# A change to a kernel

A Trainium2 kernel in Tile for eight cores. Each change is traced through the code before it is run; then its result is given, and at the end why.

## The inputs

From the reference program:

~~~python
kernel_name = 'mk_seq_postln_d1_jaxref_r4_9e5422'
~~~

The reference program's inputs, by name, type and shape, before any split over the cores:

~~~text
L0_attn_x: bfloat16 [4, 1024, 512]
L0_attn_Wq_sem: bfloat16 [512, 512]
L0_attn_Wk_sem: bfloat16 [512, 128]
L0_attn_Wq_geo: bfloat16 [512, 512]
L0_attn_Wk_geo: bfloat16 [512, 128]
L0_attn_Wv: bfloat16 [512, 256]
L0_attn_Wo: bfloat16 [1024, 512]
L0_attn_logit_scale: bfloat16 [16]
L0_ffn_SU_ug: bfloat16 [512]
L0_ffn_SU_dp: bfloat16 [2048]
L0_ffn_Wscale_ug: bfloat16 [4096]
L0_ffn_Wscale_dp: bfloat16 [512]
L0_ffn_W_up: bfloat16 [2048, 512]
L0_ffn_W_gate: bfloat16 [2048, 512]
L0_ffn_W_down: bfloat16 [512, 2048]
~~~

## The kernel

This version passes the check below.

~~~python
import numpy as np
import ml_dtypes
import concourse.bass as bass
import concourse.tile as tile
from concourse import mybir
from contextlib import ExitStack
F32 = mybir.dt.float32
BF = mybir.dt.bfloat16
ACT = mybir.ActivationFunctionType
ALU = mybir.AluOpType
AX = mybir.AxisListType
ALL8 = ("core_a", "core_b", "hbm")
NEG = -1.0e9
def input_shard_spec():
    return {
        "L0_attn_x": (("core_a", "core_b"), None, None),
        "L0_ffn_W_up": (ALL8, None),
        "L0_ffn_W_gate": (ALL8, None),
        "L0_ffn_W_down": (ALL8, None),
        "L0_ffn_Wscale_dp": (ALL8,),
    }
def _bf(a):
    return np.ascontiguousarray(np.asarray(a, np.float32).astype(ml_dtypes.bfloat16))
C_ID, C_H, C_HN, C_DS, C_M4, C_M8, C_M2, C_VM, C_END = 0, 128, 256, 384, 400, 404, 412, 414, 478
T_C, T_K, T_QR, T_M, T_LM, T_END = 0, 432, 560, 1584, 1632, 2144
def _tables():
    t = {}
    inv = 1.0 / 10000.0 ** (np.arange(0, 32, 2, dtype=np.float64) / 32)
    h1 = np.array([[1.0]])
    for _ in range(7):
        h1 = np.block([[h1, h1], [h1, -h1]])
    p = np.arange(128)
    c = np.zeros((128, C_END))
    c[:, C_ID : C_ID + 128] = np.eye(128)
    c[:, C_H : C_H + 128] = h1
    c[:, C_HN : C_HN + 128] = -h1
    c[p, C_DS + p % 16] = 1
    c[p, C_M4 + p // 32] = 1
    c[p, C_M8 + p // 16] = 1
    c[p, C_M2 + p // 64] = 1
    for j in range(8):
        c[p, C_VM + 8 * j + (2 * j + p // 64) % 8] = 1
    t["const"] = _bf(c)
    tri = np.where(p[None, :] <= p[:, None], 0.0, NEG)
    tb, ab = [], []
    for h in range(2):
        rem = [384 * h + 128 * j for j in range(3)] + [384 * (1 - h) + 128 * j for j in range(3)]
        loc = [768 + 128 * h, 768 + 128 * (1 - h)]
        m = np.zeros((128, T_END))
        cw = np.zeros((128, 6, 2, 33))
        for j, base in enumerate(rem):
            a = (base + p)[:, None] * inv[None, :]
            for b in range(2):
                sl = slice(64 * b, 64 * b + 64)
                cw[sl, j, b, 0:16] = np.cos(a[sl]) / 64
                cw[sl, j, b, 16:32] = np.sin(a[sl]) / 64
                cw[sl, j, b, 32] = 1 / 64
        m[:, 0:396] = cw.reshape(128, 396)
        m[:, 428] = 1 / 256
        k = []
        for base in loc:
            a = (base + p)[:, None] * inv[None, :]
            cc, ss = np.cos(a), np.sin(a)
            k.append(np.concatenate([cc, cc, -ss, ss], 1))
        m[:, T_K : T_K + 128] = np.stack(k, 1).reshape(128, 128)
        own = np.concatenate([384 * h + np.arange(384), loc[0] + p])
        ang = own[None, :] * inv[p % 16][:, None]
        m[:, T_QR : T_QR + 512] = np.cos(ang)
        m[:, T_QR + 512 : T_QR + 1024] = np.sin(ang)
        blk_end = np.concatenate([[s + 63, s + 127] for s in rem])
        a_ = np.ones((128, 4))
        b_ = np.zeros((128, 2))
        mk = np.zeros((128, 4, 12))
        for j, base in enumerate(rem[:3] + loc[:1]):
            pos = base + p
            mk[:, j] = np.where(blk_end[None, :] <= pos[:, None], 0.0, NEG)
            none = pos < 63
            a_[none, j] = 0.0
            if j == 0:
                b_[none] = [1 / 268.0, 256 / 268.0]
        m[:, T_M : T_M + 48] = mk.reshape(128, 48)
        m[:, T_LM : T_LM + 512] = np.concatenate([tri, np.full((128, 128), NEG if h == 0 else 0.0)] * 2, 1)
        tb.append(m)
        ab.append(np.concatenate([a_, b_], 1))
    t["tab"] = _bf(np.stack(tb))
    t["abtab"] = np.ascontiguousarray(np.stack(ab).astype(np.float32))
    return t
def kernel(tc, ins, outs):
    nc = tc.nc
    out = outs[0]
    tabs = {k: nc.inline_tensor(v, name="tb_" + k) for k, v in _tables().items()}
    V, S, G, PE, SY = nc.vector, nc.scalar, nc.gpsimd, nc.tensor, nc.sync
    pid = SY.partition_id()
    half = SY.snap(pid % 2)
    x_in = ins["L0_attn_x"]
    with ExitStack() as es:
        cst = es.enter_context(tc.sbuf_pool(name="cst", bufs=1))
        wk2 = es.enter_context(tc.sbuf_pool(name="wk2", bufs=2))
        ovp = es.enter_context(tc.sbuf_pool(name="ovp", bufs=1))
        psf = es.enter_context(tc.psum_pool(name="psf", bufs=5))
        psl = es.enter_context(tc.psum_pool(name="psl", bufs=3))
        def ps():
            return psf.tile([128, 512], F32, name="f")
        def pl_():
            return psl.tile([128, 512], F32, name="l")
        def pt():
            return ps()[:].bitcast(BF)
        def ptl():
            return pl_()[:].bitcast(BF)
        K = 1024
        OFF = dict(
            oall=0, wqs=0, qg=8 * K, ra=12 * K, rb=14 * K, wqG=16 * K, wT=20 * K, wkg=24 * K, wks=25 * K, wv=26 * K, z=28 * K,
            hB=32 * K, om=36 * K, bf0=32 * K, bf1=36 * K,
            hA=40 * K, wus=44 * K, wgs=46 * K, selS=48 * K, selG=49 * K, selA=50 * K,
        )
        def sb(shape, dt, name):
            if name in OFF:
                return ovp.tile(shape, dt, name=name, offset=OFF[name])
            return cst.tile(shape, dt, name=name)
        ET = mybir.EngineType
        es.enter_context(tc.manual_schedule(engines={ET.PE, ET.DVE, ET.Activation, ET.Pool}))
        const = sb([128, C_END], BF, "const")
        wus = sb([128, 2, 512], BF, "wus")
        wgs = sb([128, 2, 512], BF, "wgs")
        vec = sb([128, 16], BF, "vec")
        xa = sb([128, 8, 512], BF, "xa")
        xv = x_in[0]
        wkg = sb([128, 4, 128], BF, "wkg")
        wks = sb([128, 4, 128], BF, "wks")
        wv = sb([128, 4, 256], BF, "wv")
        tab = sb([128, T_END], BF, "tab")
        wqs = sb([128, 2, 4, 512], BF, "wqs")
        lsb = sb([128, 16], BF, "lsb")
        wds = sb([64, 16, 128], BF, "wds")
        abtab = sb([128, 6], F32, "abtab")
        wo = sb([128, 8, 512], BF, "wo")
        wsc = ins["L0_ffn_Wscale_ug"]
        def ldx(dst, start, n):
            SY.dma_start(out=dst, in_=xv[bass.ds(start, n * 128), :].rearrange("(j p) d -> p j d", p=128))
        def ldt(a, b):
            SY.dma_start(out=tab[:, a:b], in_=tabs["tab"][bass.ds(half, 1), :, a:b].rearrange("a p n -> p (a n)"))
        gpid = G.partition_id()
        ldx(xa[:, 3:4, :], half * 128 + 768, 1)
        S.dma_start(out=const[:], in_=tabs["const"][:, :])
        for nm, dst in (("L0_attn_Wk_geo", wkg), ("L0_attn_Wk_sem", wks), ("L0_attn_Wv", wv)):
            S.dma_start(out=dst[:], in_=ins[nm][:, :].rearrange("(p c) n -> p c n", c=4))
        ldx(xa[:, 7:8, :], half * (-128) + 896, 1)
        ldx(xa[:, 0:3, :], half * 384, 3)
        ldt(0, T_QR)
        ldx(xa[:, 4:7, :], half * (-384) + 384, 3)
        G.dma_start(out=lsb[:], in_=ins["L0_attn_logit_scale"][:].partition_broadcast(128))
        for u in range(2):
            G.dma_start(
                out=vec[:, 2 * u : 2 * u + 2], in_=wsc[bass.ds(gpid * 256 + 2048 * u, 256)].rearrange("(t p) -> p t", p=128)
            )
        G.dma_start(out=vec[:, 4:6], in_=ins["L0_ffn_SU_dp"][bass.ds(gpid * 256, 256)].rearrange("(t p) -> p t", p=128))
        G.dma_start(out=vec[:, 6:10], in_=ins["L0_ffn_SU_ug"][:].rearrange("(t p) -> p t", p=128))
        SY.dma_start(out=wqs[:, 1], in_=ins["L0_attn_Wq_geo"][:, :].rearrange("(p c) n -> p c n", c=4))
        ldt(T_QR, T_LM)
        SY.dma_start(out=wus[:], in_=ins["L0_ffn_W_up"][:, :].rearrange("(t p) n -> p t n", p=128))
        SY.dma_start(out=wgs[:], in_=ins["L0_ffn_W_gate"][:, :].rearrange("(t p) n -> p t n", p=128))
        SY.dma_start(out=wqs[:, 0], in_=ins["L0_attn_Wq_sem"][:, :].rearrange("(p c) n -> p c n", c=4))
        ldt(T_LM, T_END)
        SY.dma_start(out=wo[:], in_=ins["L0_attn_Wo"][:, :].rearrange("(c p) n -> p c n", p=128))
        SY.dma_start(out=wds[:].rearrange("p a n -> p (a n)"), in_=ins["L0_ffn_W_down"][:, :])
        G.dma_start(out=vec[0:64, 10:11], in_=ins["L0_ffn_Wscale_dp"][:].rearrange("(t p) -> p t", p=64))
        SY.dma_start(out=abtab[:], in_=tabs["abtab"][bass.ds(half, 1), :, :].rearrange("a p n -> p (a n)"))
        warm = sb([128, 1], F32, "warm")
        V.memset(warm[:], 0.0)
        S.activation(out=warm[:], in_=warm[:], func=ACT.Exp)
        wz = sb([128, 512], BF, "wz")
        V.memset(wz[:], 0.0)
        kT = sb([128, 4, 2, 256], BF, "kT")
        selA = sb([128, 4, 64], BF, "selA")
        selB = sb([128, 2, 8, 64], BF, "selB")
        V.memset(selA[:], 0.0)
        V.memset(selB[:], 0.0)
        V.memset(kT[:], 0.0)
        p = ps()
        for _ in range(11):
            PE.matmul(p[:], wz[:, 0:128], wz[:], start=True, stop=True)
        ident, hp, hn = (const[:, a : a + 128] for a in (C_ID, C_H, C_HN))
        hm4, hm8, hm2 = const[:, C_M4 : C_M4 + 4], const[:, C_M8 : C_M8 + 8], const[:, C_M2 : C_M2 + 2]
        wug = [sb([128, 8, 1024], BF, f"wug{s}") for s in range(2)]
        wd = sb([128, 8, 1024], BF, "wd")
        ces = ExitStack()
        cc = ces.enter_context(
            tc.collective(replica_groups=[list(range(8))], shared_outs=[wug[0][:], wug[1][:], wd[:]], sems=3)
        )
        selS = sb([128, 4, 4, 32], BF, "selS")
        idg = ident.rearrange("p (g d) -> p g d", g=4)
        G.tensor_copy(selS[:], idg.unsqueeze(2).to_broadcast([128, 4, 4, 32]))
        selG = sb([128, 2, 2, 2, 4, 16], BF, "selG")
        for ch in range(2):
            for s in range(2):
                src = idg[:, 2 * ch : 2 * ch + 2, 16 * s : 16 * s + 16]
                G.tensor_copy(selG[:, ch, s], src.unsqueeze(2).to_broadcast([128, 2, 4, 16]))
        G.tensor_copy(selA[:, :, 0:32], idg)
        for s in range(2):
            G.tensor_copy(selB[:, s, :, 32 + 16 * s : 48 + 16 * s], ident.rearrange("p (h d) -> p h d", h=8))
        lsc = sb([128, 16], F32, "lsc")
        S.activation(out=lsc[:], in_=lsb[:], func=ACT.Exp)
        V.tensor_scalar(out=lsc[:], in0=lsc[:], scalar1=float(1.0 / np.sqrt(32.0)), scalar2=None, op0=ALU.mult)
        def head_scale(mask, n, name):
            tmp = sb([128, 16 // n, n], F32, name + "t")
            V.tensor_tensor(
                out=tmp[:],
                in0=lsc[:].rearrange("p (a n) -> p a n", n=n),
                in1=mask.unsqueeze(1).to_broadcast([128, 16 // n, n]),
                op=ALU.mult,
            )
            r = sb([128, 16 // n], F32, name)
            V.tensor_reduce(out=r[:], in_=tmp[:], axis=AX.X, op=ALU.add)
            return r
        sc4, sc8 = head_scale(hm4, 4, "sc4"), head_scale(hm8, 8, "sc8")
        xT = sb([128, 4, 5, 128], BF, "xT")
        def xpose(slot, tl, eng):
            p = ptl() if slot > 2 else pt()
            for c in range(4):
                PE.transpose(p[:, 128 * c : 128 * c + 128], xa[:, tl, c::4], ident)
            src = p[:, 0:512].rearrange("p (c t) -> p c t", c=4)
            if eng is V:
                V.tensor_copy(xT[:, :, slot, :], src)
            else:
                S.copy(xT[:, :, slot, :], src)
        xpose(3, 3, V)
        xpose(4, 7, S)
        xpose(0, 0, V)
        xpose(1, 1, S)
        xpose(2, 2, V)
        wkx = sb([128, 4, 4, 2, 16], BF, "wkx")
        wkg5 = wkg[:].rearrange("p c (g s d) -> p c g s d", g=4, s=2)
        G.tensor_scalar(out=wkx[:, :, :, 0], in0=wkg5[:, :, :, 1], scalar1=-1.0, scalar2=None, op0=ALU.mult)
        G.tensor_copy(wkx[:, :, :, 1], wkg5[:, :, :, 0])
        knA = sb([128, 8, 2, 64], BF, "knA")
        vn = sb([128, 2, 256], BF, "vn")
        pk, pv_ = pl_(), pl_()
        for i, slot in enumerate((3, 4)):
            for c in range(4):
                PE.matmul(pk[:, 256 * i : 256 * i + 128], xT[:, c, slot, :], wkg[:, c], start=(c == 0), stop=(c == 3))
            for c in range(4):
                PE.matmul(pk[:, 256 * i + 128 : 256 * i + 256], xT[:, c, slot, :], wks[:, c], start=(c == 0), stop=(c == 3))
            for c in range(4):
                PE.matmul(pv_[:, 256 * i : 256 * i + 256], xT[:, c, slot, :], wv[:, c], start=(c == 0), stop=(c == 3))
        pk4 = pk[:].rearrange("p (i k g d) -> p i k g d", i=2, k=2, g=4)
        t1 = sb([128, 2, 4, 32], F32, "t1")
        t2 = sb([128, 2, 4, 32], F32, "t2")
        kt = tab[:, T_K : T_K + 128].rearrange("p (i k d) -> p i k d", i=2, k=2)
        for i in range(2):
            V.tensor_tensor(out=t1[:, i], in0=pk4[:, i, 0], in1=kt[:, i, 0].unsqueeze(1).to_broadcast([128, 4, 32]), op=ALU.mult)
            for s in range(2):
                V.tensor_tensor(
                    out=t2[:, i, :, 16 * s : 16 * s + 16],
                    in0=pk4[:, i, 0, :, 16 - 16 * s : 32 - 16 * s],
                    in1=kt[:, i, 1, 16 * s : 16 * s + 16].unsqueeze(1).to_broadcast([128, 4, 16]),
                    op=ALU.mult,
                )
            S.copy(
                knA[:, 4 * i : 4 * i + 4, :, 0:32],
                pk4[:, i, 1].unsqueeze(2).to_broadcast([128, 4, 2, 32]),
            )
        S.copy(vn[:].rearrange("p i n -> p (i n)"), pv_[:])
        V.tensor_tensor(
            out=knA[:, :, :, 32:64],
            in0=t1[:].rearrange("p i g d -> p (i g) d").unsqueeze(2).to_broadcast([128, 8, 2, 32]),
            in1=t2[:].rearrange("p i g d -> p (i g) d").unsqueeze(2).to_broadcast([128, 8, 2, 32]),
            op=ALU.add,
        )
        z = sb([128, 4, 432], BF, "z")
        for c in range(4):
            p = ps()
            for j in range(6):
                tl = j if j < 3 else j + 1
                PE.matmul(p[:, 66 * j : 66 * j + 66], xa[:, tl, c::4], tab[:, 66 * j : 66 * j + 66], start=True, stop=True)
            PE.matmul(p[:, 396:432], xa[:, 3, c::4], tab[:, 396:432], start=True, stop=False)
            PE.matmul(p[:, 396:432], xa[:, 7, c::4], tab[:, 396:432], start=False, stop=True)
            S.copy(z[:, c], p[:, 0:432])
        zb = z[:, :, 0:396].rearrange("p c (n k) -> p c n k", k=33)
        def zmean(c, n):
            return z[:, c, 32 : 32 + 33 * (n - 1) + 1 : 33]
        wqG = sb([128, 4, 2, 2, 8, 16], BF, "wqG")
        for ch in range(2):
            for s in range(2):
                V.tensor_copy(
                    wqG[:, :, ch, s],
                    wqs[:, 1, :, 256 * ch : 256 * ch + 256].rearrange("p c (h s d) -> p s c h d", h=8, s=2)[:, s],
                )
        p = ptl()
        for i in range(2):
            for g in range(4):
                PE.transpose(
                    p[:, g * 256 + i * 128 : g * 256 + i * 128 + 128],
                    knA[:, 4 * i + g].rearrange("p a b -> p (a b)"),
                    ident,
                )
        xo = xT[:, :, 0:4, :].rearrange("p c t n -> p c (t n)")
        qg = sb([128, 2, 2, 512], BF, "qg")
        qr = sb([128, 2, 2, 512], BF, "qr")
        ra = sb([128, 2, 512], BF, "ra")
        rb = sb([128, 2, 512], BF, "rb")
        cosb, sinb = tab[:, T_QR : T_QR + 512], tab[:, T_QR + 512 : T_QR + 1024]
        def q_geo(ch, s):
            p = ps()
            for c in range(4):
                PE.matmul(p[:], wqG[:, c, ch, s].rearrange("p h d -> p (h d)"), xo[:, c], start=(c == 0), stop=(c == 3))
            S.activation(out=qg[:, s, ch, :], in_=p[:], func=ACT.Copy, scale=sc8[:, ch : ch + 1])
        def rope(ch):
            G.tensor_tensor(out=qr[:, 0, ch], in0=qg[:, 0, ch], in1=cosb, op=ALU.mult)
            V.tensor_tensor(out=qr[:, 1, ch], in0=qg[:, 0, ch], in1=sinb, op=ALU.mult)
            V.tensor_tensor(out=rb[:, ch], in0=qg[:, 1, ch], in1=cosb, op=ALU.mult)
            V.tensor_tensor(out=ra[:, ch], in0=qg[:, 1, ch], in1=sinb, op=ALU.mult)
            V.tensor_tensor(out=qr[:, 1, ch], in0=qr[:, 1, ch], in1=rb[:, ch], op=ALU.add)
            V.tensor_tensor(out=qr[:, 0, ch], in0=qr[:, 0, ch], in1=ra[:, ch], op=ALU.subtract)
        for s in range(2):
            r = slice(64 * s, 64 * s + 64)
            V.tensor_copy(kT[r, :, s, :], p[r, :].rearrange("p (g n) -> p g n", g=4))
        wsu = sb([128, 2], F32, "wsu")
        V.tensor_tensor(out=wsu[:], in0=vec[:, 0:2], in1=vec[:, 4:6], op=ALU.mult)
        sug = sb([128, 4], F32, "sug")
        V.tensor_scalar(out=sug[:], in0=vec[:, 6:10], scalar1=float(512.0**-0.5), scalar2=None, op0=ALU.mult)
        diag = sb([128, 4, 128], BF, "diag")
        for t in range(2):
            V.tensor_scalar(out=diag[:, t], in0=ident, scalar1=wsu[:, t : t + 1], scalar2=None, op0=ALU.mult)
            V.tensor_scalar(out=diag[:, 2 + t], in0=ident, scalar1=vec[:, 2 + t : 3 + t], scalar2=None, op0=ALU.mult)
        q_geo(0, 0)
        pg = ps()
        pgv = pg[:, 0:192].rearrange("p (n f) -> p n f", f=16)
        for c in range(4):
            PE.matmul(pgv, wkg[:, c], zb[:, c, :, 0:16], start=(c == 0), stop=False)
        for c in range(4):
            PE.matmul(pgv, wkx[:, c].rearrange("p g s d -> p (g s d)"), zb[:, c, :, 16:32], start=False, stop=(c == 3))
        pm = ps()
        for c in range(4):
            PE.matmul(pm[:, 0:12], wks[:, c], zmean(c, 12), start=(c == 0), stop=(c == 3))
        for g in range(4):
            for c in range(4):
                for s in range(2):
                    PE.matmul(
                        pm[64 * s : 64 * s + 64, 16 + 16 * g : 16 + 16 * g + 13],
                        wv[:, c, 64 * g : 64 * g + 64],
                        zmean(c, 13),
                        start=False,
                        stop=(c == 3),
                        skip_group_check=True,
                    )
        gsel = sb([128, 12, 16], F32, "gsel")
        V.tensor_tensor(out=gsel[:], in0=pgv, in1=const[:, C_DS : C_DS + 16].unsqueeze(1).to_broadcast([128, 12, 16]), op=ALU.mult)
        kp = sb([128, 2, 12], BF, "kp")
        with nc.allow_low_precision(reason="bf16 keys"):
            V.tensor_reduce(out=kp[:, 1], in_=gsel[:], axis=AX.X, op=ALU.add)
        S.copy(kp[:, 0], pm[:, 0:12])
        q_geo(0, 1)
        pr = ps()
        for g in range(4):
            o = pr[:, 12 * g : 12 * g + 12]
            PE.matmul(o, selS[:, g].rearrange("p h d -> p (h d)"), kp[:, 0], start=True, stop=True)
        for ch in range(2):
            for s in range(2):
                o = pr[:, 48 + 12 * (2 * ch + s) : 60 + 12 * (2 * ch + s)]
                PE.matmul(o, selG[:, ch, s].rearrange("p g h d -> p (g h d)"), kp[:, 1], start=True, stop=True)
        kbS = sb([128, 4, 4, 12], BF, "kbS")
        kbG = sb([128, 4, 8, 12], BF, "kbG")
        for kb, off, mask, n in ((kbS, 0, hm4, 4), (kbG, 48, hm8, 8)):
            V.tensor_tensor(
                out=kb[:],
                in0=pr[:, off : off + 48].rearrange("p (a n) -> p a n", a=4).unsqueeze(2).to_broadcast([128, 4, n, 12]),
                in1=mask.unsqueeze(1).unsqueeze(3).to_broadcast([128, 4, n, 12]),
                op=ALU.mult,
            )
        rope(0)
        vbd = sb([128, 8, 8, 13], BF, "vbd")
        pvv = pm[:, 16:80].rearrange("p (g n) -> p g n", g=4)[:, :, 0:13]
        vm = const[:, C_VM : C_VM + 64].rearrange("p (j h) -> p j h", j=8)
        for jj in range(2):
            V.tensor_tensor(
                out=vbd[:].rearrange("p (g j) h n -> p j g h n", j=2)[:, jj],
                in0=pvv.unsqueeze(2).to_broadcast([128, 4, 8, 13]),
                in1=vm.rearrange("p (g j) h -> p j g h", j=2)[:, jj].unsqueeze(3).to_broadcast([128, 4, 8, 13]),
                op=ALU.mult,
            )
        q_geo(1, 0)
        q_geo(1, 1)
        rope(1)
        wT = sb([128, 4, 2, 2, 128], BF, "wT")
        for c in range(4):
            p = ps()
            for s in range(2):
                for u in range(2):
                    r = 2 * s + u
                    PE.matmul(
                        p[:, 128 * r : 128 * r + 128], (wgs if u else wus)[:, s, 128 * c : 128 * c + 128], diag[:, 2 * u + s], start=True, stop=True
                    )
            dst = wT[:, c].rearrange("p s u n -> p (s u n)")
            if c % 2:
                S.copy(dst, p[:])
            else:
                V.tensor_copy(dst, p[:])
        def had_mm(s, co2):
            p = ps()
            for k in range(2):
                co = 2 * co2 + k
                for ci in range(4):
                    hm = hn if bin(ci & co).count("1") % 2 else hp
                    PE.matmul(
                        p[:, 256 * k : 256 * k + 256],
                        hm,
                        wT[:, ci, s].rearrange("p u n -> p (u n)"),
                        start=(ci == 0),
                        stop=(ci == 3),
                    )
            return p
        wugm = [sb([128, 4, 256], BF, f"wugm{s}") for s in range(2)]
        def had_evac(s, co2, p, eng):
            for k in range(2):
                co = 2 * co2 + k
                src = p[:, 256 * k : 256 * k + 256]
                if eng[k] is S:
                    S.activation(out=wugm[s][:, co, :], in_=src, func=ACT.Copy, scale=sug[:, co : co + 1])
                else:
                    V.tensor_scalar(out=wugm[s][:, co, :], in0=src, scalar1=sug[:, co : co + 1], scalar2=None, op0=ALU.mult)
        def had_send(s):
            cc.remote_dma_broadcast_einops(
                wug[s][:], wugm[s][:].rearrange("p c n -> p (c n)"), remote_sem=cc.sems[s], repeat="R p f -> S p R f"
            )
        qS = sb([128, 4, 512], BF, "qS")
        for g in range(4):
            p = ps()
            for c in range(4):
                PE.matmul(p[:], wqs[:, 0, c, 128 * g : 128 * g + 128], xo[:, c], start=(c == 0), stop=(c == 3))
            S.activation(out=qS[:, g, :], in_=p[:], func=ACT.Copy, scale=sc4[:, g : g + 1])
        qL = sb([128, 8, 128], BF, "qL")
        def local_q(b):
            p = pl_()
            for jj in range(4):
                j = 4 * b + jj
                o = p[:, 128 * jj : 128 * jj + 128]
                a = 2 * (j % 2)
                PE.matmul(o, selA[:, a : a + 2].rearrange("p s k -> p (s k)"), qS[:, j // 2, 384:512], start=True, stop=False)
                a = 2 * (j % 4)
                for s in range(2):
                    PE.matmul(o, selB[:, s, a : a + 2].rearrange("p s k -> p (s k)"), qr[:, s, j // 4, 384:512], start=False, stop=(s == 1))
            S.copy(qL[:, 4 * b : 4 * b + 4].rearrange("p j n -> p (j n)"), p[:])
        def mexp(t):
            return tab[:, T_M + 12 * t : T_M + 12 * t + 12].unsqueeze(1).to_broadcast([128, 16, 12])
        x2 = sb([128, 4, 512], BF, "x2")
        x2T = sb([128, 4, 512], BF, "x2T")
        mhalf = sb([128, 1], F32, "mhalf")
        G.memset(mhalf[:], -0.5)
        def ln_stats(zz, sfx=""):
            st = wk2.tile([128, 6], F32, name="st" + sfx)
            V.bn_stats(st[:], zz)
            mv = wk2.tile([128, 2], F32, name="mv" + sfx)
            V.bn_aggr(mv[:], st[:])
            rs = wk2.tile([128, 1], F32, name="rs" + sfx)
            V.tensor_scalar(out=rs[:], in0=mv[:, 1:2], scalar1=1e-5, scalar2=None, op0=ALU.add)
            G.tensor_tensor(out=rs[:], in0=rs[:], in1=mhalf[:], op=ALU.pow)
            return mv, rs
        def ln_apply(dst, zz, mv, rs):
            V.tensor_scalar(out=dst, in0=zz, scalar1=mv[:, 0:1], scalar2=rs[:, 0:1], op0=ALU.subtract, op1=ALU.mult)
        def ln_apply_act(dst, zz, mv, rs):
            nb = wk2.tile([128, 1], F32, name="nb")
            V.scalar_tensor_tensor(out=nb[:], in0=mv[:, 0:1], scalar=-1.0, in1=rs[:], op0=ALU.mult, op1=ALU.mult)
            S.activation(out=dst, in_=zz, func=ACT.Identity, scale=rs[:, 0:1], bias=nb[:, 0:1])
        def x2_transpose(t, q, eng):
            for c in range(4):
                PE.transpose(q[:, 128 * c : 128 * c + 128], x2[:, t, 128 * c : 128 * c + 128], ident)
            src = q[:, 0:512].rearrange("p (c n) -> p c n", c=4)
            (eng.copy if eng is S else eng.tensor_copy)(x2T[:, :, 128 * t : 128 * t + 128], src)
        def pool_scores(o, t):
            r = slice(128 * t, 128 * t + 128)
            for g in range(4):
                PE.matmul(o[:, 48 * g : 48 * g + 48], qS[:, g, r], kbS[:, g].rearrange("p h n -> p (h n)"), start=(g == 0), stop=False, skip_group_check=True)
            for ch in range(2):
                for s in range(2):
                    PE.matmul(
                        o[:, 96 * ch : 96 * ch + 96],
                        qr[:, s, ch, r],
                        kbG[:, 2 * ch + s].rearrange("p h n -> p (h n)"),
                        start=False,
                        stop=False,
                        skip_group_check=True,
                    )
            PE.matmul(o.rearrange("p (h n) -> p h n", h=16), ident, mexp(t), start=False, stop=True, skip_group_check=True)
        smR = sb([128, 48, 12], F32, "smR")
        mxR = sb([128, 48], F32, "mxR")
        suR = sb([128, 48], F32, "suR")
        ppR = sb([128, 48, 13], BF, "ppR")
        G.memset(ppR[:, 16:48, 12:13], 0.0)
        pTR = sb([104, 6, 128], BF, "pTR")
        smL = sb([128, 16, 12], F32, "smL")
        nm = sb([128, 16], F32, "nm")
        lmask = tab[:, T_LM : T_LM + 512]
        pl = sb([128, 16, 256], BF, "pl")
        lsum = sb([128, 16], F32, "lsum")
        lp = {}
        def pair_mm(hg):
            p = lp[hg] = pl_()
            PE.matmul(p[:], qL[:, hg], kT[:, hg // 2].rearrange("p s n -> p (s n)"), start=True, stop=False)
            PE.matmul(p[:], ident, lmask, start=False, stop=True)
        def pair_max(hg):
            ml = wk2.tile([128, 2], F32, name="ml")
            V.tensor_reduce(out=ml[:], in_=lp[hg][:].rearrange("p (h n) -> p h n", h=2), axis=AX.X, op=ALU.max, negate=True)
            r = slice(2 * hg, 2 * hg + 2)
            V.tensor_tensor(out=nm[:, r], in0=nm[:, r], in1=ml[:], op=ALU.min)
        def pair_exp(hg):
            for s in range(2):
                h = 2 * hg + s
                S.activation(
                    out=pl[:, h, :], in_=lp[hg][:, 256 * s : 256 * s + 256], func=ACT.Exp, bias=nm[:, h : h + 1], accum_out=lsum[:, h : h + 1]
                )
        sdp = sb([64, 1], F32, "sdp")
        V.tensor_scalar(out=sdp[:], in0=vec[0:64, 10:11], scalar1=float(2048.0**-0.5), scalar2=None, op0=ALU.mult)
        ddp = sb([64, 64], BF, "ddp")
        V.tensor_scalar(out=ddp[:], in0=const[0:64, C_ID : C_ID + 64], scalar1=sdp[:, 0:1], scalar2=None, op0=ALU.mult)
        G.tensor_copy(ppR[:, 0:16, 12:13], abtab[:, 5:6].unsqueeze(1).to_broadcast([128, 16, 1]))
        ppL = sb([128, 16, 13], BF, "ppL")
        G.memset(ppL[:, :, 12:13], 0.0)
        hA = sb([128, 16, 384], BF, "hA")
        hB = sb([128, 16, 128], BF, "hB")
        order = [2 * r + s for s in range(2) for r in range(8)]
        def wsl(m, u, c):
            o = 256 * c + 128 * u
            return wug[m % 2][:, m // 2, o : o + 128]
        up = {}
        def up_mm(m):
            pgt, pu = up[m] = ps(), ps()
            for dstp, u in ((pgt, 1), (pu, 0)):
                for c in range(4):
                    PE.matmul(dstp[:, 0:384], wsl(m, u, c), x2T[:, c, 0:384], start=(c == 0), stop=(c == 3))
        def up_act(m):
            pgt, pu = up[m]
            sg = wk2.tile([128, 384], BF, name="sg")
            S.activation(out=sg[:], in_=pgt[:, 0:384], func=ACT.Silu)
            V.tensor_tensor(out=hA[:, m, :], in0=pu[:, 0:384], in1=sg[:], op=ALU.mult)
        sgt = {}
        def up_tanh_act(m):
            sg = sgt[m] = wk2.tile([128, 384], BF, name="sg")
            S.activation(out=sg[:], in_=up[m][0][:, 0:384], func=ACT.Tanh, scale=0.5)
        def up_tanh_dve(m):
            pgt, pu = up[m]
            sg = sgt[m]
            V.scalar_tensor_tensor(out=sg[:], in0=sg[:], scalar=1.0, in1=pgt[:, 0:384], op0=ALU.add, op1=ALU.mult)
            V.scalar_tensor_tensor(out=hA[:, m, :], in0=pu[:, 0:384], scalar=0.5, in1=sg[:], op0=ALU.mult, op1=ALU.mult)
        h0 = had_mm(0, 0)
        had_evac(0, 0, h0, (S, S))
        pA, pB = ps(), ps()
        pool_scores(pA[:, 0:192], 0)
        pool_scores(pA[:, 192:384], 1)
        pool_scores(pB[:, 0:192], 2)
        groups = ((pA, 0, 32), (pB, 32, 16))
        for p, a, n in groups:
            v = p[:, 0 : 12 * n].rearrange("p (h n) -> p h n", n=12)
            V.tensor_reduce(out=mxR[:, a : a + n], in_=v, axis=AX.X, op=ALU.max)
            V.tensor_tensor(out=smR[:, a : a + n], in0=v, in1=mxR[:, a : a + n].unsqueeze(2).to_broadcast([128, n, 12]), op=ALU.subtract)
            S.activation(out=smR[:, a : a + n], in_=smR[:, a : a + n], func=ACT.Exp)
        h0 = had_mm(0, 1)
        had_evac(0, 1, h0, (S, S))
        had_send(0)
        vwo = sb([104, 2, 512], BF, "vwo")
        for a in range(2):
            p = ps()
            for j in range(4):
                PE.matmul(p[0:104, :], vbd[:, 4 * a + j].rearrange("p h n -> p (h n)"), wo[:, 4 * a + j, :], start=(j == 0), stop=(j == 3))
            S.copy(vwo[:, a, :], p[0:104, :])
        qt = pt()
        pos = [ps(), ps(), ps()]
        PE.matmul(pos[0][:], ident, xa[:, 0, :], start=True, stop=False)
        for gi, (_, a, n) in enumerate(groups):
            r = slice(a, a + n)
            k0, k1 = a // 8, (a + n) // 8
            V.tensor_reduce(out=suR[:, r], in_=smR[:, r], axis=AX.X, op=ALU.add)
            V.reciprocal(suR[:, r], suR[:, r])
            V.tensor_tensor(out=ppR[:, r, 0:12], in0=smR[:, r], in1=suR[:, r].unsqueeze(2).to_broadcast([128, n, 12]), op=ALU.mult)
            if a == 0:
                V.tensor_scalar(
                    out=ppR[:, 0:16, 0:12], in0=ppR[:, 0:16, 0:12], scalar1=abtab[:, 0:1], scalar2=abtab[:, 4:5], op0=ALU.mult, op1=ALU.add
                )
            for k in range(k0, k1):
                PE.transpose(qt[0:104, 128 * k : 128 * k + 128], ppR[:, 8 * k : 8 * k + 8].rearrange("p h n -> p (h n)"), ident)
            (V.tensor_copy if gi else S.copy)(pTR[:, k0:k1].rearrange("p a n -> p (a n)"), qt[0:104, 128 * k0 : 128 * k1])
            if gi == 0:
                PE.matmul(pos[1][:], ident, xa[:, 1, :], start=True, stop=False)
                PE.matmul(pos[2][:], ident, xa[:, 2, :], start=True, stop=False)
        for t in range(3):
            for a in range(2):
                PE.matmul(pos[t][:], pTR[:, 2 * t + a, :], vwo[:, a, :], start=False, stop=(a == 1))
        local_q(0)
        ms = [ln_stats(pos[0][:], "0"), ln_stats(pos[1][:], "1")]
        ln_apply_act(x2[:, 0, :], pos[0][:], *ms[0])
        local_q(1)
        pL = pl_()
        pool_scores(pL[:, 0:192], 3)
        vL = pL[:, 0:192].rearrange("p (h n) -> p h n", n=12)
        pair_mm(0)
        ms.append(ln_stats(pos[2][:], "2"))
        ln_apply_act(x2[:, 1, :], pos[1][:], *ms[1])
        x2_transpose(0, pt(), S)
        V.tensor_reduce(out=nm[:], in_=vL, axis=AX.X, op=ALU.max, negate=True)
        ln_apply(x2[:, 2, :], pos[2][:], *ms[2])
        x2_transpose(1, pt(), S)
        S.copy(smL[:], vL)
        x2_transpose(2, pt(), V)
        pair_mm(1)
        pair_max(0)
        pair_exp(0)
        pair_mm(2)
        cc.wait_inc(cc.sems[0], 16, acquire=[wug[0][:]])
        h1 = {}
        def hadamard_1(i):
            h1[0] = had_mm(1, i)
            had_evac(1, i, h1[0], (S, S))
            if i:
                had_send(1)
        aT = sb([128, 8, 128], BF, "aT")
        wdT = sb([128, 16, 64], BF, "wdT")
        bf0 = sb([128, 16, 64], F32, "bf0")
        bf1 = sb([128, 16, 64], F32, "bf1")
        wdm = sb([128, 16, 64], BF, "wdm")
        def wd_transpose(a):
            p = pl_()
            for m in range(8):
                PE.matmul(p[:, 64 * m : 64 * m + 64], wds[:, 8 * a + m, :], ddp[:], start=True, stop=True)
            S.copy(wdT[:, 8 * a : 8 * a + 8, :].rearrange("p a n -> p (a n)"), p[:])
        def wd_hadamard(a):
            p = pl_()
            PE.matmul(p[:], hp, wdT[:, 8 * a : 8 * a + 8, :].rearrange("p a n -> p (a n)"), start=True, stop=True)
            S.copy(bf0[:, 8 * a : 8 * a + 8, :].rearrange("p a n -> p (a n)"), p[:])
        def wd_butterflies():
            cur, nxt = bf0, bf1
            for st in (1, 2, 4, 8):
                dst = wdm if st == 8 else nxt
                iv = cur[:].rearrange("p (b two s) n -> p b two (s n)", two=2, s=st)
                ov = dst[:].rearrange("p (b two s) n -> p b two (s n)", two=2, s=st)
                G.tensor_tensor(out=ov[:, :, 0], in0=iv[:, :, 0], in1=iv[:, :, 1], op=ALU.add)
                G.tensor_tensor(out=ov[:, :, 1], in0=iv[:, :, 0], in1=iv[:, :, 1], op=ALU.subtract)
                cur, nxt = dst, cur
            cc.remote_dma_broadcast_einops(
                wd[:], wdm[:].rearrange("p c n -> p (c n)"), remote_sem=cc.sems[2], repeat="R p f -> S p R f"
            )
        side = {
            0: lambda: hadamard_1(0),
            1: lambda: hadamard_1(1),
            2: lambda: wd_transpose(0),
            3: lambda: wd_transpose(1),
            4: lambda: wd_hadamard(0),
            5: lambda: (wd_hadamard(1), wd_butterflies()),
        }
        for k in range(7):
            j = k + 1
            if k:
                up_tanh_act(order[k - 1])
            pair_max(j)
            if k:
                up_tanh_dve(order[k - 1])
            pair_exp(j)
            up_mm(order[k])
            if k in side:
                side[k]()
            if k < 5:
                pair_mm(k + 3)
        up_tanh_act(order[6])
        up_tanh_dve(order[6])
        exL = sb([128, 16, 12], F32, "exL")
        V.tensor_tensor(out=smL[:], in0=smL[:], in1=nm[:].unsqueeze(2).to_broadcast([128, 16, 12]), op=ALU.add)
        S.activation(out=exL[:], in_=smL[:], func=ACT.Exp)
        su = sb([128, 16], F32, "su")
        V.tensor_reduce(out=su[:], in_=exL[:], axis=AX.X, op=ALU.add)
        V.tensor_tensor(out=su[:], in0=su[:], in1=lsum[:], op=ALU.add)
        ri = sb([128, 16], F32, "ri")
        V.reciprocal(ri[:], su[:])
        V.tensor_tensor(out=ppL[:, :, 0:12], in0=exL[:], in1=ri[:].unsqueeze(2).to_broadcast([128, 16, 12]), op=ALU.mult)
        def norm(g):
            for h in range(4 * g, 4 * g + 4):
                V.tensor_scalar(out=pl[:, h, :], in0=pl[:, h, :], scalar1=ri[:, h : h + 1], scalar2=None, op0=ALU.mult)
        plTs = {}
        def ptrans(g):
            q = ptl()
            qv = q[:].rearrange("p (h i n) -> p h i n", h=4, i=2)
            for h in range(4):
                for i in range(2):
                    PE.transpose(qv[:, h, i], pl[:, 4 * g + h, 128 * i : 128 * i + 128], ident)
            plTs[g] = plT = wk2.tile([128, 4, 2, 128], BF, name="plT")
            (S.copy if g % 2 else V.tensor_copy)(plT[:].rearrange("p h i n -> p (h i n)"), q[:])
        def pvmul(g):
            pa = pl_()
            for s in range(2):
                for i in range(2):
                    PE.matmul(
                        pa[64 * s : 64 * s + 64, 0:256],
                        vn[:, i, 64 * g : 64 * g + 64],
                        plTs[g][:].rearrange("p (a s) i n -> p s i a n", s=2)[:, s, i],
                        start=(i == 0),
                        stop=(i == 1),
                    )
            (V.tensor_copy if g % 2 else S.copy)(aT[:, 2 * g : 2 * g + 2, :].rearrange("p a n -> p (a n)"), pa[:, 0:256])
        pTL = sb([104, 2, 128], BF, "pTL")
        loc = {}
        def ppl_trans():
            q = ptl()
            for a in range(2):
                PE.transpose(q[0:104, 128 * a : 128 * a + 128], ppL[:, 8 * a : 8 * a + 8].rearrange("p h n -> p (h n)"), ident)
            V.tensor_copy(pTL[:].rearrange("p a n -> p (a n)"), q[0:104, 0:256])
        def out_proj():
            p = loc["p"] = pl_()
            PE.matmul(p[:], ident, xa[:, 3, :], start=True, stop=False)
            for a in range(2):
                PE.matmul(p[:], pTL[:, a, :], vwo[:, a, :], start=False, stop=False)
            for j in range(8):
                PE.matmul(p[:], aT[:, j, :], wo[:, j, :], start=False, stop=(j == 7))
        def local_ln():
            mv, rs = ln_stats(loc["p"][:], "3")
            ln_apply(x2[:, 3, :], loc["p"][:], mv, rs)
        steps = {
            7: (lambda: norm(0),),
            8: (lambda: norm(1),),
            9: (lambda: ptrans(0), lambda: norm(2)),
            10: (lambda: pvmul(0), lambda: ptrans(1), lambda: norm(3)),
            11: (lambda: pvmul(1), lambda: ptrans(2)),
            12: (lambda: pvmul(2), lambda: ptrans(3)),
            13: (lambda: pvmul(3), ppl_trans),
            14: (out_proj, local_ln),
        }
        for k in range(7, 16):
            if k == 8:
                cc.wait_inc(cc.sems[1], 16, acquire=[wug[1][:]])
            up_mm(order[k])
            for f in steps.get(k, ()):
                f()
            up_act(order[k])
        x2_transpose(3, ptl(), V)
        cc.wait_inc(cc.sems[2], 16, acquire=[wd[:]])
        ces.close()
        om = sb([128, 4, 512], BF, "om")
        oall = sb([128, 4, 8, 512], BF, "oall")
        c2 = es.enter_context(
            tc.collective(replica_groups=[list(range(8))], shared_outs=[oall[:, t] for t in range(4)], sems=4)
        )
        def up_b():
            for b in range(4):
                pgt, pu = ps(), ps()
                ms = order[4 * b : 4 * b + 4]
                for dstp, u in ((pgt, 1), (pu, 0)):
                    for k, m in enumerate(ms):
                        for c in range(4):
                            PE.matmul(dstp[:, 128 * k : 128 * k + 128], wsl(m, u, c), x2T[:, c, 384:512], start=(c == 0), stop=(c == 3))
                sg = wk2.tile([128, 512], BF, name="sgB")
                S.activation(out=sg[:], in_=pgt[:], func=ACT.Silu)
                V.tensor_tensor(
                    out=hB[:, ms[0] : ms[0] + 7 : 2, :],
                    in0=pu[:].rearrange("p (k n) -> p k n", k=4),
                    in1=sg[:].rearrange("p (k n) -> p k n", k=4),
                    op=ALU.mult,
                )
        def down(t):
            p = pl_()
            if t == 3:
                PE.matmul(p[:], ident, x2[:, t, :], start=True, stop=False)
            for k, m in enumerate(order):
                lh = hA[:, m, 128 * t : 128 * t + 128] if t < 3 else hB[:, m, :]
                PE.matmul(
                    p[:].rearrange("p (r o) -> p r o", r=8),
                    lh,
                    wd[:, :, 64 * m : 64 * m + 64],
                    start=(k == 0 and t < 3),
                    stop=(k == 15),
                )
            if t < 3:
                zz = wk2.tile([128, 512], F32, name="zz")
                V.tensor_tensor(out=zz[:], in0=p[:], in1=x2[:, t, :], op=ALU.add)
                src = zz
            else:
                src = p
            mv, rs = ln_stats(src[:], "o")
            ln_apply(om[:, t, :], src[:], mv, rs)
            c2.remote_dma_broadcast_einops(oall[:, t], om[:, t, :], remote_sem=c2.sems[t], repeat="R p f -> S p R f")
            c2.wait_inc(c2.sems[t], 16, acquire=[oall[:, t]])
            ov = out[:, :, :]
            for h in range(2):
                base = 384 * h + 128 * t if t < 3 else 768 + 128 * h
                src = oall[:, t].rearrange("p (b h) d -> p h b d", h=2)[:, h]
                SY.dma_start(out=ov[:, base : base + 128, :].rearrange("b p d -> p b d"), in_=src)
        down(0)
        down(1)
        down(2)
        up_b()
        down(3)
~~~

## The check

Each version is built for the chip and then run in the instruction-level simulator with its race detector on. The run must end, and the outputs must be finite and agree with the reference within bounds. A version can fail by a data race, a semaphore race, a deadlock, NaN or inf, wrong values, a read of memory that it has not written, or a refusal by the build. The simulator fills memory that was never written with NaN and refuses most reads of bytes that still belong to an earlier tile. Tile gives a tile its slot at its first write; tiles of one tag take their slots in the order in which the code first writes them, while other ready work may be reordered; a deadlock over slots is found when the kernel is built.

## Change 1, to the kernel above

~~~diff
--- before.py
+++ after.py
@@ -110,7 +110,7 @@
         K = 1024
         OFF = dict(
             oall=0, wqs=0, qg=8 * K, ra=12 * K, rb=14 * K, wqG=16 * K, wT=20 * K, wkg=24 * K, wks=25 * K, wv=26 * K, z=28 * K,
-            hB=32 * K, om=36 * K, bf0=32 * K, bf1=36 * K,
+            hB=32 * K, om=36 * K, hb0=32 * K, hb1=36 * K, bf0=32 * K, bf1=36 * K,
             hA=40 * K, wus=44 * K, wgs=46 * K, selS=48 * K, selG=49 * K, selA=50 * K,
         )
         def sb(shape, dt, name):
@@ -146,6 +146,7 @@
             S.dma_start(out=dst[:], in_=ins[nm][:, :].rearrange("(p c) n -> p c n", c=4))
         ldx(xa[:, 7:8, :], half * (-128) + 896, 1)
         ldx(xa[:, 0:3, :], half * 384, 3)
+        SY.dma_start(out=wqs[:, 0], in_=ins["L0_attn_Wq_sem"][:, :].rearrange("(p c) n -> p c n", c=4))
         ldt(0, T_QR)
         ldx(xa[:, 4:7, :], half * (-384) + 384, 3)
         G.dma_start(out=lsb[:], in_=ins["L0_attn_logit_scale"][:].partition_broadcast(128))
@@ -159,7 +160,6 @@
         ldt(T_QR, T_LM)
         SY.dma_start(out=wus[:], in_=ins["L0_ffn_W_up"][:, :].rearrange("(t p) n -> p t n", p=128))
         SY.dma_start(out=wgs[:], in_=ins["L0_ffn_W_gate"][:, :].rearrange("(t p) n -> p t n", p=128))
-        SY.dma_start(out=wqs[:, 0], in_=ins["L0_attn_Wq_sem"][:, :].rearrange("(p c) n -> p c n", c=4))
         ldt(T_LM, T_END)
         SY.dma_start(out=wo[:], in_=ins["L0_attn_Wo"][:, :].rearrange("(c p) n -> p c n", p=128))
         SY.dma_start(out=wds[:].rearrange("p a n -> p (a n)"), in_=ins["L0_ffn_W_down"][:, :])
@@ -266,6 +266,13 @@
             in1=t2[:].rearrange("p i g d -> p (i g) d").unsqueeze(2).to_broadcast([128, 8, 2, 32]),
             op=ALU.add,
         )
+        xo = xT[:, :, 0:4, :].rearrange("p c t n -> p c (t n)")
+        qS = sb([128, 4, 512], BF, "qS")
+        for g in range(4):
+            p = ps()
+            for c in range(4):
+                PE.matmul(p[:], wqs[:, 0, c, 128 * g : 128 * g + 128], xo[:, c], start=(c == 0), stop=(c == 3))
+            S.activation(out=qS[:, g, :], in_=p[:], func=ACT.Copy, scale=sc4[:, g : g + 1])
         z = sb([128, 4, 432], BF, "z")
         for c in range(4):
             p = ps()
@@ -293,7 +300,6 @@
                     knA[:, 4 * i + g].rearrange("p a b -> p (a b)"),
                     ident,
                 )
-        xo = xT[:, :, 0:4, :].rearrange("p c t n -> p c (t n)")
         qg = sb([128, 2, 2, 512], BF, "qg")
         qr = sb([128, 2, 2, 512], BF, "qr")
         ra = sb([128, 2, 512], BF, "ra")
@@ -391,10 +397,7 @@
                         p[:, 128 * r : 128 * r + 128], (wgs if u else wus)[:, s, 128 * c : 128 * c + 128], diag[:, 2 * u + s], start=True, stop=True
                     )
             dst = wT[:, c].rearrange("p s u n -> p (s u n)")
-            if c % 2:
-                S.copy(dst, p[:])
-            else:
-                V.tensor_copy(dst, p[:])
+            S.copy(dst, p[:])
         def had_mm(s, co2):
             p = ps()
             for k in range(2):
@@ -422,12 +425,6 @@
             cc.remote_dma_broadcast_einops(
                 wug[s][:], wugm[s][:].rearrange("p c n -> p (c n)"), remote_sem=cc.sems[s], repeat="R p f -> S p R f"
             )
-        qS = sb([128, 4, 512], BF, "qS")
-        for g in range(4):
-            p = ps()
-            for c in range(4):
-                PE.matmul(p[:], wqs[:, 0, c, 128 * g : 128 * g + 128], xo[:, c], start=(c == 0), stop=(c == 3))
-            S.activation(out=qS[:, g, :], in_=p[:], func=ACT.Copy, scale=sc4[:, g : g + 1])
         qL = sb([128, 8, 128], BF, "qL")
         def local_q(b):
             p = pl_()
@@ -481,6 +478,11 @@
                         skip_group_check=True,
                     )
             PE.matmul(o.rearrange("p (h n) -> p h n", h=16), ident, mexp(t), start=False, stop=True, skip_group_check=True)
+        def butterfly(cur, dst, st):
+            iv = cur[:].rearrange("p (b two s) n -> p b two (s n)", two=2, s=st)
+            ov = dst[:].rearrange("p (b two s) n -> p b two (s n)", two=2, s=st)
+            G.tensor_tensor(out=ov[:, :, 0], in0=iv[:, :, 0], in1=iv[:, :, 1], op=ALU.add)
+            G.tensor_tensor(out=ov[:, :, 1], in0=iv[:, :, 0], in1=iv[:, :, 1], op=ALU.subtract)
         smR = sb([128, 48, 12], F32, "smR")
         mxR = sb([128, 48], F32, "mxR")
         suR = sb([128, 48], F32, "suR")
@@ -592,6 +594,8 @@
         pool_scores(pL[:, 0:192], 3)
         vL = pL[:, 0:192].rearrange("p (h n) -> p h n", n=12)
         pair_mm(0)
+        hb0 = sb([128, 4, 256], F32, "hb0")
+        hb1 = sb([128, 4, 256], F32, "hb1")
         ms.append(ln_stats(pos[2][:], "2"))
         ln_apply_act(x2[:, 1, :], pos[1][:], *ms[1])
         x2_transpose(0, pt(), S)
@@ -600,17 +604,20 @@
         x2_transpose(1, pt(), S)
         S.copy(smL[:], vL)
         x2_transpose(2, pt(), V)
-        pair_mm(1)
+        ph = [pl_(), pl_()]
+        for ci in range(4):
+            PE.matmul(
+                ph[ci // 2][:, 256 * (ci % 2) : 256 * (ci % 2) + 256], hp, wT[:, ci, 1].rearrange("p u n -> p (u n)"), start=True, stop=True
+            )
         pair_max(0)
         pair_exp(0)
+        for a in range(2):
+            S.copy(hb0[:, 2 * a : 2 * a + 2, :].rearrange("p a n -> p (a n)"), ph[a][:])
+        butterfly(hb0, hb1, 1)
+        butterfly(hb1, hb0, 2)
+        pair_mm(1)
         pair_mm(2)
         cc.wait_inc(cc.sems[0], 16, acquire=[wug[0][:]])
-        h1 = {}
-        def hadamard_1(i):
-            h1[0] = had_mm(1, i)
-            had_evac(1, i, h1[0], (S, S))
-            if i:
-                had_send(1)
         aT = sb([128, 8, 128], BF, "aT")
         wdT = sb([128, 16, 64], BF, "wdT")
         bf0 = sb([128, 16, 64], F32, "bf0")
@@ -626,22 +633,21 @@
             PE.matmul(p[:], hp, wdT[:, 8 * a : 8 * a + 8, :].rearrange("p a n -> p (a n)"), start=True, stop=True)
             S.copy(bf0[:, 8 * a : 8 * a + 8, :].rearrange("p a n -> p (a n)"), p[:])
         def wd_butterflies():
-            cur, nxt = bf0, bf1
-            for st in (1, 2, 4, 8):
-                dst = wdm if st == 8 else nxt
-                iv = cur[:].rearrange("p (b two s) n -> p b two (s n)", two=2, s=st)
-                ov = dst[:].rearrange("p (b two s) n -> p b two (s n)", two=2, s=st)
-                G.tensor_tensor(out=ov[:, :, 0], in0=iv[:, :, 0], in1=iv[:, :, 1], op=ALU.add)
-                G.tensor_tensor(out=ov[:, :, 1], in0=iv[:, :, 0], in1=iv[:, :, 1], op=ALU.subtract)
-                cur, nxt = dst, cur
+            butterfly(bf0, bf1, 1)
+            butterfly(bf1, bf0, 2)
+            butterfly(bf0, bf1, 4)
+            butterfly(bf1, wdm, 8)
             cc.remote_dma_broadcast_einops(
                 wd[:], wdm[:].rearrange("p c n -> p (c n)"), remote_sem=cc.sems[2], repeat="R p f -> S p R f"
             )
+        def wug1_send():
+            for co in range(4):
+                S.activation(out=wugm[1][:, co, :], in_=hb0[:, co, :], func=ACT.Copy, scale=sug[:, co : co + 1])
+            had_send(1)
         side = {
-            0: lambda: hadamard_1(0),
-            1: lambda: hadamard_1(1),
-            2: lambda: wd_transpose(0),
-            3: lambda: wd_transpose(1),
+            1: lambda: wd_transpose(0),
+            2: lambda: wd_transpose(1),
+            3: wug1_send,
             4: lambda: wd_hadamard(0),
             5: lambda: (wd_hadamard(1), wd_butterflies()),
         }
@@ -718,7 +724,7 @@
             11: (lambda: pvmul(1), lambda: ptrans(2)),
             12: (lambda: pvmul(2), lambda: ptrans(3)),
             13: (lambda: pvmul(3), ppl_trans),
-            14: (out_proj, local_ln),
+            14: (out_proj,),
         }
         for k in range(7, 16):
             if k == 8:
@@ -727,7 +733,7 @@
             for f in steps.get(k, ()):
                 f()
             up_act(order[k])
-        x2_transpose(3, ptl(), V)
+        local_ln()
         cc.wait_inc(cc.sems[2], 16, acquire=[wd[:]])
         ces.close()
         om = sb([128, 4, 512], BF, "om")
@@ -751,27 +757,7 @@
                     in1=sg[:].rearrange("p (k n) -> p k n", k=4),
                     op=ALU.mult,
                 )
-        def down(t):
-            p = pl_()
-            if t == 3:
-                PE.matmul(p[:], ident, x2[:, t, :], start=True, stop=False)
-            for k, m in enumerate(order):
-                lh = hA[:, m, 128 * t : 128 * t + 128] if t < 3 else hB[:, m, :]
-                PE.matmul(
-                    p[:].rearrange("p (r o) -> p r o", r=8),
-                    lh,
-                    wd[:, :, 64 * m : 64 * m + 64],
-                    start=(k == 0 and t < 3),
-                    stop=(k == 15),
-                )
-            if t < 3:
-                zz = wk2.tile([128, 512], F32, name="zz")
-                V.tensor_tensor(out=zz[:], in0=p[:], in1=x2[:, t, :], op=ALU.add)
-                src = zz
-            else:
-                src = p
-            mv, rs = ln_stats(src[:], "o")
-            ln_apply(om[:, t, :], src[:], mv, rs)
+        def send(t):
             c2.remote_dma_broadcast_einops(oall[:, t], om[:, t, :], remote_sem=c2.sems[t], repeat="R p f -> S p R f")
             c2.wait_inc(c2.sems[t], 16, acquire=[oall[:, t]])
             ov = out[:, :, :]
@@ -779,8 +765,48 @@
                 base = 384 * h + 128 * t if t < 3 else 768 + 128 * h
                 src = oall[:, t].rearrange("p (b h) d -> p h b d", h=2)[:, h]
                 SY.dma_start(out=ov[:, base : base + 128, :].rearrange("b p d -> p b d"), in_=src)
+        def down(t):
+            p = pl_()
+            for k, m in enumerate(order):
+                PE.matmul(
+                    p[:].rearrange("p (r o) -> p r o", r=8),
+                    hA[:, m, 128 * t : 128 * t + 128],
+                    wd[:, :, 64 * m : 64 * m + 64],
+                    start=(k == 0),
+                    stop=(k == 15),
+                )
+            zz = wk2.tile([128, 512], F32, name="zz")
+            V.tensor_tensor(out=zz[:], in0=p[:], in1=x2[:, t, :], op=ALU.add)
+            mv, rs = ln_stats(zz[:], "o")
+            ln_apply(om[:, t, :], zz[:], mv, rs)
+            send(t)
+        def down_last():
+            st = sb([128, 2, 6], F32, "stL")
+            hs = []
+            for f in range(2):
+                p = pl_()
+                hs.append(p)
+                PE.matmul(p[:, 0:256], ident, x2[:, 3, 256 * f : 256 * f + 256], start=True, stop=False)
+                for k, m in enumerate(order):
+                    PE.matmul(
+                        p[:, 0:256].rearrange("p (r o) -> p r o", r=4),
+                        hB[:, m, :],
+                        wd[:, 4 * f : 4 * f + 4, 64 * m : 64 * m + 64],
+                        start=False,
+                        stop=(k == 15),
+                    )
+                V.bn_stats(st[:, f], p[:, 0:256])
+            mv = sb([128, 2], F32, "mvL")
+            V.bn_aggr(mv[:], st[:])
+            rs = sb([128, 1], F32, "rsL")
+            V.tensor_scalar(out=rs[:], in0=mv[:, 1:2], scalar1=1e-5, scalar2=None, op0=ALU.add)
+            G.tensor_tensor(out=rs[:], in0=rs[:], in1=mhalf[:], op=ALU.pow)
+            ln_apply_act(om[:, 3, 256:512], hs[1][:, 0:256], mv, rs)
+            ln_apply(om[:, 3, 0:256], hs[0][:, 0:256], mv, rs)
+            send(3)
         down(0)
+        x2_transpose(3, pt(), V)
         down(1)
         down(2)
         up_b()
-        down(3)
+        down_last()
~~~

### Trace

1. The diff, hunk by hunk.
 - `OFF` gains `hb0=32*K, hb1=36*K`, the same bytes as `hB`/`bf0` and `om`/`bf1`.
 - The `wqs[:, 0]` load moves earlier on the SY queue.
 - `xo` and the `qS` loop (four `ps()` tiles, tag "f") move before the `z` loop.
 - All four `wT` evacuations go to ScalarE.
 - A helper `butterfly` is split out of `wd_butterflies`.
 - After `pair_mm(0)`, half 1 of the Hadamard goes to two `pl_()` tiles `ph`, is copied to `hb0`, and takes two Pool butterflies. `pair_mm(1)` moves behind them.
 - `hadamard_1` goes. `side` is renumbered, and `wug1_send` at 3 scales into `wugm[1]` and sends on `cc.sems[1]`.
 - `local_ln` moves behind the k loop. `x2_transpose(3, ...)` moves behind `down(0)` and takes a "f" tile.
 - `down` is split: `send(t)` for the exchange, and `down_last` with two half-width "l" tiles and new tiles `stL`, `mvL`, `rsL`.

2. The early `qS` loop reads `wqs[:, 0]`, `xo` and `sc4`. The load is issued on SY well before, and Tile tracks it by the tile. `xo` covers `xT` slots 0..3, written by four of the five `xpose` calls above. `sc4` comes from `head_scale`, earlier on VectorE. Does ScalarE or PE wait on something issued later on itself? The activations follow `S.copy(vn...)`, whose matmuls precede `qS` on PE. The four "f" tiles are each released by one activation, and five slots exist, so there is no cycle. The name `p` is reassigned, but `p = ptl()` for the `kT` transposes comes after `z`, and the `kT` copies still read that tile because `q_geo` has its own local `p`.

3. Moving `wT` copies to ScalarE changes one reader of each "f" tile. ScalarE may read PSUM and write SBUF, and both later users of `wT` (`had_mm(0, ..)` and the `ph` matmuls) follow on PE. Closed by the tile dependency on `wT`.

4. Is the factored Hadamard the same sum? Before, column block co was the sum over ci of (-1)^popcount(ci & co) times hp·wT[ci], by `hn if bin(ci & co)...`. Now `hb0[:, ci]` holds hp·wT[ci, 1], with ci = 0,1 in `ph[0]` and 2,3 in `ph[1]`, columns 256·(ci%2). `butterfly(hb0, hb1, 1)` has b=2, two=2, s=1: pairs (0,1) and (2,3). `butterfly(hb1, hb0, 2)` has b=1, s=2: pairs (0,2), (1,3), as 512-element runs. For co=3 this gives (w0-w1)-(w2-w3), the signs +,-,-,+; the popcounts 0,1,1,2 agree. Values stay fp32 until `wugm[1]`, scaled by `sug[:, co]` as in `had_evac`.

5. Legality of those operands: `ph[a][:]` is 512 fp32, one bank, with two start/stop matmuls in disjoint columns. The second start clears only bits, as the Trainium skill's PSUM page states (`first_mm` clears has_written, not data), and nothing accumulates afterwards. GpSimd touches only `hb0` and `hb1`, both SBUF. In the second butterfly each Pool instruction reads the partitions its own core wrote, and its overwrite of `hb0` is tracked.

6. Slots of "l", three in all. At `pair_mm(0)`: `local_q` tiles are copied out, `pL` is live, `lp[0]` live. `ph[0]` takes the third. `ph[1]` needs `pL` or another released: its readers `V.tensor_reduce(out=nm...)` and `S.copy(smL[:], vL)` are both written earlier. Does that `S.copy` wait on PE work behind `ph`? It stands behind the ScalarE copies of `x2_transpose(0)` and `(1)`, whose transposes precede `ph` on PE. `x2_transpose(2)` on PE needs `ln_apply(x2[:, 2])`, also earlier on VectorE. No cycle. Then `pair_exp(0)` frees `lp[0]`, the `hb0` copies free `ph`, and `pair_mm(1)`, `pair_mm(2)` take two.

7. Loop trips. k=0: `pair_max(1)`, `pair_exp(1)`, no side, `pair_mm(3)`: live lp2, lp3. k=1: lp2 consumed, `wd_transpose(0)` takes a slot and its copy follows, `pair_mm(4)`: at most three live. k=3: `wug1_send` takes no PSUM. k=5: `wd_hadamard(1)` with lp7 left, then `wd_butterflies`. k=6: `pair_max(7)`. Three slots are enough.

8. Overlapping offsets. `hb0` is 4·256·4 = 4096 bytes, 32K to 36K; `hb1` is 36K to 40K; `z` ends at 28K+3456, below. Is `bf0` first written while `hb0` is still needed? The last readers of `hb0` are the `wug1_send` activations at side 3; `wd_hadamard(0)` writes `bf0` at side 4 on the same engine, later in program order. `hb1`'s last reader is `butterfly(hb1, hb0, 2)`, before `bf1`'s first write. `hB` and `om` are first written in `up_b` and `down(0)`, after `wd_butterflies`. First-write order is hb, bf, then hB/om, so releases point forward.

9. Semaphores: `had_send(0)`, then the wait on `sems[0]`, then send 1 at k=3 and send 2 at k=5; the wait on `sems[1]` is at k=8 and on `sems[2]` after the loop. Every wait has its send earlier in program order on each core, with one send per semaphore and 16 awaited as before.

10. `local_ln` after k=15 holds the `out_proj` tile longer; no "l" tile is asked for between, since k=15 has no step. `x2[:, 3]` is written there, before `x2_transpose(3, ...)` behind `down(0)`. Does anyone read `x2T[:, :, 384:512]` earlier? `up_mm` reads 0:384; `up_b` follows the transpose. `down(0)` reads `x2[:, 0]` only. The "f" tile is free once `up_act(15)` has run.

11. `down_last`: for f=0, columns 0..255, r=4, o=64, with `wd[:, 0:4, ...]`; f=1 takes `wd[:, 4:8, ...]`. This matches the r=8 layout split at 256. The identity matmul opens each group over all 256 columns, then 16 matmuls add and k=15 stops. Could the reads collide with PE or each other? The halves are separate "l" tiles, hence separate banks: `bn_stats` of half 0 and PE on half 1 differ in bank, as do ScalarE on `hs[1]` and VectorE on `hs[0]`. `zz` is gone here, as with t=3 before.

12. Statistics: `st[:, f]` is [128, 6], both written before `bn_aggr` on `st[:]`, now [128, 2, 6]. Equal halves of 256 give the mean and variance over 512. The Trainium skill does not say what rank `bn_aggr` accepts; twelve contiguous values, two groups of six, is the operand's evident use. `mvL` and `rsL` are written before `ln_apply_act` and `ln_apply` read them, and `om[:, 3]` is filled in both halves before `send(3)`. The three tiles add only small space.

13. Weighing: no fault was found. The riskiest new access is `hb0`/`hb1` sharing bytes with `bf0`/`bf1`; it is closed by `3: wug1_send` standing before `4: lambda: wd_hadamard(0)`. The remaining doubt is the three-dimensional `bn_aggr` input. The forecast is a pass.

Verdict before the run: it passes the check (chance of passing: 88 in 100).

### Result

The version passed the check.

## Why change 1 passed

A near version deadlocked:

~~~text
concourse.bass_interp.DeadlockException: Deadlock detected!
Tile l_686 (needed by I-689, InstMatmult from kernel.py::601) is waiting for a slot of tag 'l' (without tag= or offset=, a tile's tag is its name) of pool 'psl' (bufs=3); all of that tag's slots are held by l_670, l_680, l_685.
If the tiles on a line above must be live at the same time, raise bufs= for their tag or give some of them another tag.
Core 0, ins I-690, InstMatmult from kernel.py::601 deadlocked waiting for instruction I-689, InstMatmult from kernel.py::601 to start in instruction I-690
[cut]
~~~

From that version to this one:

~~~diff
--- before.py
+++ after.py
@@ -597,9 +597,4 @@
         hb0 = sb([128, 4, 256], F32, "hb0")
         hb1 = sb([128, 4, 256], F32, "hb1")
-        ph = [pl_(), pl_()]
-        for ci in range(4):
-            PE.matmul(
-                ph[ci // 2][:, 256 * (ci % 2) : 256 * (ci % 2) + 256], hp, wT[:, ci, 1].rearrange("p u n -> p (u n)"), start=True, stop=True
-            )
         ms.append(ln_stats(pos[2][:], "2"))
         ln_apply_act(x2[:, 1, :], pos[1][:], *ms[1])
@@ -610,4 +605,9 @@
         S.copy(smL[:], vL)
         x2_transpose(2, pt(), V)
+        ph = [pl_(), pl_()]
+        for ci in range(4):
+            PE.matmul(
+                ph[ci // 2][:, 256 * (ci % 2) : 256 * (ci % 2) + 256], hp, wT[:, ci, 1].rearrange("p u n -> p (u n)"), start=True, stop=True
+            )
         pair_max(0)
         pair_exp(0)
~~~

The tightest place is tag "l", with `psl` at `bufs=3`, where `ph = [pl_(), pl_()]` wants two slots. At that point `pL` and `lp[0]` already hold two. `lp[0]` is read by `pair_max(0)` and `pair_exp(0)`, and on ScalarE `pair_exp(0)` is written after `S.copy(smL[:], vL)`, so it cannot be free before `pL`. Hence `ph[1]` needs `pL`'s slot, and the last reader of `pL` is `S.copy(smL[:], vL)`.

Here that copy, and the PE transposes of all three `x2_transpose` calls, stand before the `ph` matmuls. PE, DVE, ACT and Pool keep the written order under `manual_schedule`, so when PE waits for the slot, nothing that the copy needs is queued behind that wait.

In the near version the `ph` matmuls stood before the transposes. PE waits there for a slot for a fourth live "l" tile. Line 601 of the message is the `ph` matmul, and its numbers fit one count in code order: `l_670` is `pL`, followed by the nine matmuls of `pool_scores`; `l_680` is `lp[0]`, followed by two matmuls and the tiles `hb0` and `hb1`; `l_685` and `l_686` are `ph[0]` and `ph[1]`; and I-689, the third `ph` matmul, is the first to write `ph[1]`. `S.copy(smL[:], vL)` is behind the ScalarE copies of `x2_transpose(0, ...)` and `(1, ...)`, whose transposes are behind the blocked matmul on PE. That is the cycle. The rule comes from the code's order and the message's slot line.

The trace in hindsight. The forecast was right. Step 6 decided it: it found `ph[1]` dependent on `pL` and asked whether `S.copy(smL[:], vL)` "wait[s] on PE work behind `ph`"; the near version's deadlock is exactly that case. Recounts agree: three slots; `hb0` 4·256·4 = 4096 bytes, 32K to 36K; popcounts 0,1,1,2 for co=3; 8 senders adding 2 make 16.

Step 9 leans on each send standing "earlier in program order"; `cc.wait_inc` by default executes nothing and holds later accesses to the acquired buffers, so its conclusion stands on those buffers. The pass settles step 12's doubt about the rank that `bn_aggr` accepts, for the build and simulator; the chip was not run. No false statement was found.

To carry over. When matmuls that take new slots of a full PSUM tag move on an in-order PE, check that the last reader of the slot they need does not wait, through another engine's queue, for PE work written after them.
